# A change to a kernel

A Trainium2 kernel in raw Bass. Each change is traced through the code before it is run; then its result is given, and at the end why.

## The inputs

The reference program's inputs, by name, type and shape:

~~~text
x: float32 [50000, 128]
src: int32 [25000]
dst: int32 [25000]
L0_gnn_W1: float32 [128, 256]
L0_gnn_b1: float32 [256]
L0_gnn_W2: float32 [256, 128]
L0_gnn_b2: float32 [128]
L1_gnn_W_msg: float32 [128, 128]
L1_gnn_b_msg: float32 [128]
L1_gnn_W_att: float32 [256, 1]
L1_gnn_b_att: float32 [1]
L1_gnn_W_ih: float32 [384, 128]
L1_gnn_b_ih: float32 [384]
L1_gnn_W_hh: float32 [384, 128]
L1_gnn_b_hh: float32 [384]
L1_gnn_gamma: float32 [128]
L1_gnn_beta: float32 [128]
~~~

## The kernel

This version passes the check below. Parts that the changes do not touch are left out, as marked.

~~~python
from contextlib import ExitStack
import concourse.bass as bass
import numpy as np
from concourse import mybir
N = 50000
E = 25000
D = 128
P = 128
J = 4
GN = J * P
NG = -(-N // GN)
NP = NG * GN
NT = NG * J
TAIL = N - (NG - 1) * GN
U = 4
KEPT = 58
FREE = NG - KEPT
FIRST_COLS = 7 * J
PAIRS = 5
STEPPED = 2
OH_SLOTS = 2
ET = -(-E // P)
BATCHES = ET // (2 * PAIRS)
REST = ET // 2 - BATCHES * PAIRS
EP = ET * P
EL = EP + P
DM = D + 2
FAST_COLS = ((0, 128), (128, 192), (320, 192))
W = len(FAST_COLS)
WT = W * NG
WIDE = 2 * P
BACK = max(at % P for at, n in FAST_COLS)
LATE = NG - 4
GATES_OF_SLOT = [len(range(first, LATE + 2, 4)) for first in (4, 2)]
GATES = sum(GATES_OF_SLOT)
OWN_ROWS = NG - 2
AD_CHUNKS = [min(P, NT - at) for at in range(0, NT, P)]
NOWHERE = 1000.0
PAD_DST = 65535
SKIP = 1 << 20
SURE = 1e30
LN_EPS = 1e-5
BN_EPS = 1e-5
ALU = mybir.AluOpType
ACT = mybir.ActivationFunctionType
AX_X = mybir.AxisListType.X
# ... lines 47 to 58 left out
def tiles_of(at, n):
    return range(at // P, -(-(at + n) // P))
SLOW = Mode([(P * j, P) for j in range(J)], P, [(0, P)] * J, [[(j, 0)] for j in range(J)], 1)
FAST = Mode(FAST_COLS, WIDE, [(at - P * tiles_of(at, n)[0], P * len(tiles_of(at, n))) for at, n in FAST_COLS],
            [[(w, P * (j - tiles_of(at, n)[0])) for w, (at, n) in enumerate(FAST_COLS) if j in tiles_of(at, n)] for j in range(J)], W)
class Group:
    def __init__(self, i, c, kept=None, unroll=U):
        self.i, self.c, self.unroll = i, c, unroll
        self.index = i * unroll + c
        self.fixed = isinstance(i, int)
        self.kept = self.index >= FREE if self.fixed else kept
    def slot(self, k):
        return self.c % k
    def done(self):
        return self.i * self.unroll + (self.c + 1)
    def freed(self, k):
        return self.i * self.unroll + (self.c + 1 - k)
    def pair(self):
        return self.i * (self.unroll // 2) + self.c // 2
    def gate_early(self):
        return self.c % 2 == 0 and not (self.fixed and not 2 <= self.index < LATE + 2)
    def gate(self):
        return self.i * (self.unroll // 2) + self.c // 2
    def gate_slot(self):
        return self.c // 2 % 2
    def gate_dma(self):
        return 16 * (self.i * (self.unroll // 4) + (self.c // 2 - 1) // 2 + 1)
    def gate_dma_freed(self):
        return 16 * (self.i * (self.unroll // 4) + (self.c // 2 - 1) // 2)
    def pairs(self):
        return self.i * (self.unroll // 2) + (self.c + 1) // 2
    def dma(self, k, n=1):
        return self.i * (16 * n * (self.unroll // k)) + 16 * n * (self.c // k + 1)
    def dma_freed(self, k, n=1):
        return self.i * (16 * n * (self.unroll // k)) + 16 * n * (self.c // k)
class Turn(Group):
    def __init__(self, i, c):
        super().__init__(i, c, unroll=8)
        self.turn = self.index
    def quads(self):
        return self.i * 2 + (self.c // 4 + 1)
    def quads_freed(self):
        return self.i * 2 + (self.c // 4 - 1)
    def half(self):
        return self.c // 4 % 2
    def closes(self):
        return self.c % 4 == 3 or self.fixed and self.turn == NG - 1
    def by_dve(self):
        return self.c % 8 == 7 or self.fixed and self.turn >= SHARED_FROM and self.c % 2 == 1
# ... lines 108 to 115 left out
    def in_quad(self):
        return [Turn(self.i, self.c - back) for back in range(self.c % 4, -1, -1)]
    def before(self):
        return Turn(self.i, self.c - 8)
def turn_at(turn):
    return Turn(*divmod(turn, 8))
SHARED_FROM = NG - 8
Y_FIRST = 6
PAIRS_READ = FREE // 2
PAIRS_ALL = NG // 2
def last_stage_pairs():
    read, held = 0, 0
    for q in range(PAIRS_ALL):
        if ((2 * q + 1) * PAIRS_READ + PAIRS_ALL) // (2 * PAIRS_ALL) > read:
            yield read, read
            read += 1
        else:
            yield PAIRS_READ + held, None
            held += 1
LAST_PAIRS = list(last_stage_pairs())
def groups_of_slot(u, k):
    return len(range(u, NG, k))
def wait_all_dmas(eng, slots, n=1, groups=NG):
    for u, sem in enumerate(slots):
        eng.wait_ge(sem, 16 * n * len(range(u, groups, len(slots))))
def wait(eng, sem, value):
    if isinstance(value, int) and value <= 0:
        return
    eng.wait_ge(sem, value)
def in_register(eng, value):
    return value if isinstance(value, int) else eng.to_reg(value)
def run_pass(eng, step, lag, kept_only=False, unroll=U):
    def at(i, u, kept=None):
        def group_of(stage_lag):
            g = Group(i, u - stage_lag, kept, unroll)
            return None if g.fixed and not (FREE if kept_only else 0) <= g.index < NG else g
        return group_of
    first, border, last = -(-(lag + unroll) // unroll), FREE // unroll, NG // unroll
    if not kept_only:
        for t in range(first * unroll):
            step(at(t // unroll, t % unroll))
        with eng.Fori(first, border) as i:
            for u in range(unroll):
                step(at(i, u, False))
    for t in range(border * unroll, (border + first) * unroll):
        step(at(t // unroll, t % unroll))
    with eng.Fori(border + first, last) as i:
        for u in range(unroll):
            step(at(i, u, True))
    for t in range(last * unroll, NG + lag):
        step(at(t // unroll, t % unroll))
def run_turns(eng, step, lag):
    def at(i, u):
        def turn_of(stage_lag):
            t = Turn(i, u - stage_lag) if not isinstance(i, int) else turn_at(i * 8 + u - stage_lag)
            return None if t.fixed and not 0 <= t.turn < NG else t
        return turn_of
    first, last = -(-(lag + 8) // 8), NG // 8 - 1
    for t in range(first * 8):
        step(at(t // 8, t % 8))
    with eng.Fori(first, last) as i:
        for u in range(8):
            step(at(i, u))
    for t in range(last * 8, NG + lag):
        step(at(t // 8, t % 8))
def build_gnn(nc, x, xT, src, dst, w1, b1, w2, b2, wmsg, bmsg, watt, batt, wih, bih, whh, bhh, gamma, beta, out):
    ctx = ExitStack()
    with ctx:
        def sb(name, shape, dt=F32):
            return ctx.enter_context(nc.sbuf_tensor(name, shape, dt))
        def sem(name):
            return ctx.enter_context(nc.semaphore(name))
        def sems(name, k):
            return [sem(f"{name}{u}") for u in range(k)]
        XP = nc.dram_tensor("XP", [NG // 2, P, 2, J * D], F32).ap()
        G2 = nc.dram_tensor("G2", [NG // 2, P, 2, J * D], F32).ap()
        MT = nc.dram_tensor("MT", [NG // 2, P, 2, J * DM], F32).ap()
        SUM = nc.dram_tensor("SUM", [NG // 2, P, 2, J * D], F32).ap()
        SUMM = nc.dram_tensor("SUMM", [NG // 2, P, 2, J * DM], F32).ap()
        OWN = nc.dram_tensor("OWN", [NG, P, J * D], F32).ap()
        YT = nc.dram_tensor("YT", [NG // 2, P, 2, GN], F32).ap()
        HT = nc.dram_tensor("HT", [FREE // 2, P, 2, GN], F32).ap()
        HN = nc.dram_tensor("HN", [FREE, P, GN], F32).ap()
        HR = nc.dram_tensor("HR", [NG, P, GN], F32).ap()
        AD = nc.dram_tensor("AD", [NG, J, P], F32).ap()
        DQ = nc.dram_tensor("DQ", [NG, J, P], F32).ap()
# ... lines 202 to 208 left out
        def group_of_table(table, g):
            return table[bass.ds(g.index, 1)].rearrange("a p n -> (a p) n")
        def half_of_pair(table, g):
            return table[bass.ds(g.pair(), 1), :, g.c % 2:g.c % 2 + 1, :].rearrange("a p b n -> (a p) (b n)")
        def pair_of_table(table, pair):
            return table[pair:pair + 1].rearrange("a p b n -> (a p) (b n)")
        def row_of_group(table, g):
            return table[bass.ds(g.index, 1)].rearrange("a j p -> a (j p)").to_broadcast([P, GN])
        bank = [ctx.enter_context(nc.psum_tensor(f"bank{b}", [P, 512], F32)) for b in range(8)]
# ... lines 218 to 220 left out
        after = sb("after", [P, P])
# ... lines 222 to 237 left out
        ROWI = sb("ROWI", [P, WT], I32)
        LOC = sb("LOC", [P, J * NG])
        WD = sb("WD", [P, J * NG])
        DINV = sb("DINV", [P, NT])
        DSQ = sb("DSQ", [P, NT])
        slow_i = sb("slow_i", [P, 1], I32)
        def several(name, n, shape, dt=F32):
            return [sb(f"{name}{u}", shape, dt) for u in range(n)]
# ... lines 246 to 270 left out
        bn = sb("bn", [P, 8])
# ... lines 272 to 278 left out
        keep = sb("keep", [P, KEPT * GN])
        def kept(g, at=0, n=GN):
            return keep[:, bass.ds((g.index - FREE) * GN + at, n)]
# ... lines 282 to 290 left out
        def early(name, shape, dt=F32):
            return first_steps.enter_context(nc.sbuf_tensor(name, shape, dt))
# ... lines 293 to 333 left out
        pages = [room[:, at:at + n] for at, n in zip(page_at, page_of)][::-1]
        def pairs_from(page, n):
            return [room[:, page_at[page] + 2 * k * GN:page_at[page] + 2 * (k + 1) * GN] for k in range(n)]
        def halves(rows):
            return [pair[:, u * GN:(u + 1) * GN] for pair in rows for u in range(2)]
        def names(*counts):
            left = iter(pages)
            return [[next(left)[:, 0:GN] for _ in range(n)] for n in counts]
# ... lines 342 to 345 left out
        n_gr = [page[:, 0:GN] for page in pages[16:18]]
        AD_ALL = DSQ
        c_y, c_ad, c_h, c_hn, c_a, c_r, c_z, c_t, (c_sq,) = names(4, 4, 4, 4, 2, 2, 2, 2, 1)
        c_sg = pages[25:27]
        c_gr = (pages[27][:, 0:GN], w12_sb[:])
        (o_t,) = names(4)
        o_ys, o_hs, o_os = pairs_from(12, 2) + pairs_from(20, 2), pairs_from(16, 2), pairs_from(4, 4)
        o_y, o_h, o_o = halves(o_ys), halves(o_hs), halves(o_os)
        loaded = sem("loaded")
        w_loaded = sem("w_loaded")
        consts = sem("consts")
        oh_ready = sem("oh_ready")
        oh_used = sem("oh_used")
        steps_ready = sem("steps_ready")
# ... lines 360 to 375 left out
        x_in, s_st = sems("x_in", 4), sems("s_st", 4) + sems("sst_oiny", 4)
# ... lines 377 to 383 left out
        n_in, n_yst, n_mst = own_st, sems("n_yst", 4), sems("mst_ost", 8)
# ... lines 385 to 387 left out
        c_iny, c_ina, h_in = sems("c_iny", 4), sems("c_ina", 4), sems("h_in", 4)
        c_sgs, c_oh, c_agg, c_aT, c_pr, c_pz, c_pi, c_rs, c_zs, c_t1, c_t2, c_ns, c_ds, c_zd, c_hh, c_sqs = (
            sem("c_" + k) for k in "sg oh agg aT pr pz pi rs zs t1 t2 ns d zd hh sqs".split())
        n_gp, gr_copied, gr_moved = a_agg, a_gs, a_st[0:2]
        bn_v, bn_r, bn_ok = sem("bn_v"), sem("bn_r"), sem("bn_ok")
        o_dve = a_trc
        o_iny, o_st = sems("o_iny", 4), n_mst[0:4]
        o_q, o_tr, o_s6, o_sd, o_dq, o_var, o_root, o_rs, o_oo = (sem("o_" + k) for k in "q tr s6 sd dq var root rs oo".split())
        def rows_stored(k):
            return 16 * groups_of_slot(k, 4)
        W_LOADS = 15
        CONSTS = 15
        ROUND = 16 * FREE // 4
        HELD = FREE // 2
        ALL = NG // 2
        s_in = x_in + [ad_st]
        X_ROUND = 16 * HELD // 5
        def scaled_stored(k):
            return 16 * len(range(k, ALL, 5)) if k < 5 else 0
        def wait_scaled_stored(eng):
            for k in range(5):
                eng.wait_ge(s_st[k], scaled_stored(k))
        def wait_written(eng, g):
            if g.by_dve():
                wait(eng, o_dve, g.written_by_dve() + NG)
            else:
                wait(eng, o_oo, g.written_by_act())
        def wait_bank_written(eng, g):
            if not (g.fixed and g.turn < 8):
                wait_written(eng, g.before())
        def messages_stored(k):
            return 16 * len(range(k, NG, 8))
        def general_clear(sp, n, table, width, stored):
            flag = sp.value_load(slow_i[0:1, 0:1], min_val=0, max_val=1)
            with sp.If(flag > 0):
                stored()
                sp.wait_ge(gen["tables"], 2 + 4 * (n + 1))
                with sp.Fori(0, ALL) as q:
                    for half in range(2):
                        sp.dma_start(table[bass.ds(q, 1), :, half:half + 1, :].rearrange("a p b n -> (a p) (b n)"), zeros[:, 0:J * width])\
                          .then_inc(gen["clear"], 16)
            stored()
# ... lines 430 to 451 left out
        def general_act(act):
            q = gen
            with act.Fori(0, ET) as t:
                act.wait_ge(q["msg"], t + 1)
                nc.scalar.activation(e_att[:, 1:2], e_att[:, 0:1], ACT.Sigmoid).then_inc(q["att"], 1)
        def general_tensor(pe, n, width):
            q = gen
            with pe.Fori(0, ET) as t:
                pe.wait_ge(q["idx"], t + (n * ET + 1))
                nc.tensor.transpose(bank[5][:, 0:P], e_col[:], ident[:]).then_inc(q["colT"], 1)
                pe.wait_ge(q["same"], t + (n * ET + 1))
                nc.tensor.matmul(bank[6][:, 0:width], e_same[:], e_msg[:, 0:width], start=True, stop=True).then_inc(q["prod"], 1)
# ... lines 464 to 503 left out
        def _(sp):
# ... lines 505 to 540 left out
            def conv(group_of):
                if g := group_of(0):
                    k = g.slot(2)
                    wait(sp, a_own, g.freed(2))
                    sp.dma_start(a_xt[k], group_of_table(xT, g)).then_inc(a_xin[k], 16)
                    sp.dma_start(a_dq[k], row_of_group(DQ, g)).then_inc(a_xin[k], 16)
                if (g := group_of(0)) and not g.kept:
                    k = g.slot(4)
                    wait(sp, a_xbs, g.index if g.fixed and g.index < 4 else g.freed(4))
                    sp.dma_start(a_x[k], half_of_pair(x, g)).then_inc(x_in[k], 16)
                if g := group_of(6):
                    k = g.slot(4)
                    wait(sp, a_gs, g.done())
                    sp.dma_start(half_of_pair(G2, g), a_g[k]).then_inc(a_st[k], 16)
                    wait(sp, a_rs, g.done())
                    sp.dma_start(group_of_table(OWN, g), a_r[k]).then_inc(own_st[k], 16)
            def conv_stored():
                wait_all_dmas(sp, a_st)
                wait_all_dmas(sp, own_st)
# ... lines 560 to 607 left out
            def gru(group_of):
                if g := group_of(0):
                    k = g.slot(4)
                    if not (g.fixed and g.index < 4):
                        wait(sp, c_sgs, g.freed(4))
                        sp.dma_start(c_ad[k], row_of_group(AD, g)).then_inc(c_ina[k], 16)
                    if g.gate_early():
                        wait(sp, gr_copied, NG + GATES + g.gate() - 2)
                        sp.dma_start(c_gr[g.gate_slot()], group_of_table(HR, g)).then_inc(gr_moved[g.gate_slot()], 16)
                if g := group_of(2):
                    k = g.slot(4)
                    wait(sp, c_ds, g.freed(4))
                    wait(sp, c_pz, g.freed(4))
                    if not (g.fixed and g.index < 2):
                        sp.dma_start(c_y[k], half_of_pair(YT, g)).then_inc(c_iny[k], 16)
                    if not g.kept:
                        wait(sp, c_t1, g.freed(4))
                        sp.dma_start(c_hn[k], group_of_table(HN, g)).then_inc(h_in[k], 16)
                if (g := group_of(7)) and not g.kept:
                    k = g.slot(4)
                    wait(sp, c_hh, g.done())
                    sp.dma_start(half_of_pair(HT, g), c_h[k]).then_inc(h_st[k], 16)
            run_pass(sp, gru, 7)
            wait_all_dmas(sp, h_st, 2, FREE)
            sp.wait_ge(c_sqs, FREE)
            for q in range(PAIRS_ALL + 7):
                if q < PAIRS_ALL:
                    pair, read = LAST_PAIRS[q]
                    if q == 2:
                        sp.wait_ge(c_sgs, NG)
                    if q >= 4:
                        sp.wait_ge(o_tr, 2 * (q - 4) + 2)
                    if read is not None:
                        if read >= 2:
                            sp.wait_ge(o_tr, 2 * LAST_PAIRS.index((read - 2, read - 2)) + 2)
                        sp.dma_start(o_hs[read % 2], pair_of_table(HT, pair)).then_inc(h_in[read % 2], 16)
                    sp.dma_start(o_ys[q % 4], pair_of_table(YT, pair)).then_inc(o_iny[q % 4], 16)
                if q >= 7:
                    done = q - 7
                    for turn in (2 * done, 2 * done + 1):
                        wait_written(sp, turn_at(turn))
                    sp.dma_start(pair_of_table(out, LAST_PAIRS[done][0]), o_os[done % 4]).then_inc(o_st[done % 4], 16)
            for k in range(4):
                sp.wait_ge(o_st[k], messages_stored(k) + 16 * len(range(k, PAIRS_ALL, 4)))
        @block.gpsimd
        def _(pool):
            exact = dict(allow_small_or_imprecise_dtypes=True)
            nc.gpsimd.iota(col_h[:], [[1, NT], [0, 2]], base=0, channel_multiplier=0, **exact).then_inc(consts, 1)
            nc.gpsimd.iota(col_s[:], [[1, NT + 1]], base=-1, channel_multiplier=0, **exact).then_inc(consts, 1)
            nc.gpsimd.iota(bound_c[:, 0:1], [[0, 1]], base=FAST_COLS[0][0], channel_multiplier=GN, **exact).then_inc(consts, 1)
            nc.gpsimd.iota(bound_c[:, 1:2], [[0, 1]], base=FAST_COLS[1][0], channel_multiplier=GN, **exact).then_inc(consts, 1)
            nc.gpsimd.iota(bound_c[:, 2:3], [[0, 1]], base=FAST_COLS[2][0], channel_multiplier=GN, **exact).then_inc(consts, 1)
            nc.gpsimd.iota(bound_r[:, 0, :], [[GN, NG]], base=FAST_COLS[0][0], channel_multiplier=0, **exact).then_inc(consts, 1)
            nc.gpsimd.iota(bound_r[:, 1, :], [[GN, NG]], base=FAST_COLS[1][0], channel_multiplier=0, **exact).then_inc(consts, 1)
            nc.gpsimd.iota(bound_r[:, 2, :], [[GN, NG]], base=FAST_COLS[2][0], channel_multiplier=0, **exact).then_inc(consts, 1)
            nc.gpsimd.memset(ones[:], 1.0).then_inc(consts, 1)
            nc.gpsimd.iota(iota_b[:], [[1, BACK + WIDE]], base=-BACK, channel_multiplier=0, **exact).then_inc(consts, 1)
            nc.gpsimd.iota(part_n[:], [[0, 1]], base=0, channel_multiplier=1, **exact).then_inc(consts, 1)
            nc.gpsimd.memset(win_one[:], 1.0).then_inc(consts, 1)
            for w, (at, n) in enumerate(FAST_COLS):
                last = nc.gpsimd.memset(inside_c[:, w:w + 1], float(n))
# ... lines 669 to 715 left out
            def norm_rows_stored():
                wait_all_dmas(pool, n_yst)
                wait_all_dmas(pool, n_mst)
                pool.wait_ge(n_agg, NG)
            pool.wait_ge(ready, 1)
            pool.wait_ge(dinv_ready, 5)
            for part, rows in enumerate(AD_CHUNKS):
                nc.gpsimd.dma_start(dq_rows[part * P:part * P + rows, :], spare[3][0:rows, part * P:(part + 1) * P]).then_inc(dq_st, 16)
            pool.wait_ge(dq_st, 16 * len(AD_CHUNKS))
            gathers(0, xp_rows, SUM, sum_rows, D, a_agg, scaled_rows_stored)
            gathers(1, g2_rows, SUM, sum_rows, D, n_agg, conv_rows_stored)
            gathers(2, mt_rows, SUMM, summ_rows, DM, c_agg, norm_rows_stored)
            pool.wait_ge(bn_ok, 2)
            for turn in range(NG):
                g = turn_at(turn)
                pair, read = LAST_PAIRS[turn // 2]
                if read is None:
                    h = kept(turn_at(2 * pair + turn % 2))
                else:
                    h = o_h[read % 2 * 2 + turn % 2]
                    pool.wait_ge(h_in[read % 2], ROUND + 16 * (read // 2 + 1))
                wait(pool, o_tr, g.freed(4))
                nc.gpsimd.tensor_scalar(o_t[g.slot(4)], h, bn[:, 5:6], bn[:, 6:7], ALU.mult, ALU.add).then_inc(o_q, 1)
        @block.scalar
        def _(act):
            act.wait_ge(consts, 2)
            act.wait_ge(oh_ready, 1)
            for n in range(BATCHES):
                slot = n % OH_SLOTS
# ... lines 745 to 779 left out
            def conv(group_of):
                if g := group_of(3):
                    k = g.slot(2)
                    wait(act, a_out, g.freed(2))
                    wait(act, a_hid, g.done())
                    for h, rows in enumerate((a_h0, a_h1)):
                        last = nc.scalar.activation(rows[k], bank[2 + 2 * k + h][:], ACT.Relu, bias=b1_sb[:, h:h + 1])
                    last.then_inc(a_relu, 1)
                if g := group_of(4):
                    k = g.slot(4)
                    wait(act, a_out, g.done())
                    wait(act, a_st[k], g.dma_freed(4))
                    for j in range(J):
                        own = slice(j * D, (j + 1) * D)
                        last = nc.scalar.activation(a_g[k][:, own], bank[6 + g.slot(2)][:, own], ACT.Copy,
                                                    scale=DINV[:, bass.ds(g.index * J + j, 1)])
                    last.then_inc(a_gs, 1)
            def conv_stored():
                wait_all_dmas(act, a_st)
                wait_all_dmas(act, own_st)
# ... lines 800 to 834 left out
            def norm_end():
                late = [Group(index // 8, index % 8, unroll=8) for index in range(LATE, NG)]
                hidden(late[0])
                wait_all_dmas(act, h_st, 1, FREE)
                act.wait_ge(n_adt, 1)
                nc.scalar.activation(n_h[3], bank[3][:], ACT.Copy).then_inc(n_ad, 1)
                reset_gate(late[0])
                for g in late[1:]:
                    hidden(g)
                nc.scalar.activation(p_q[0][:, 0:1], eps_sb[:, 0:1], ACT.Sigmoid)
                wait_all_dmas(act, n_yst)
                wait_all_dmas(act, n_mst)
                wait_all_dmas(act, h_st, 1, FREE)
                for k in range(2):
                    act.wait_ge(gr_moved[k], rows_stored(k) + 16 * GATES_OF_SLOT[k])
            def gru(group_of, mode):
                if g := group_of(4):
                    k = g.slot(2)
                    wait(act, c_pz, g.done())
                    wait(act, c_zd, g.freed(2))
                    nc.scalar.activation(c_z[k], bank_z[k][:], ACT.Sigmoid, bias=brz_sb[:, 1:2]).then_inc(c_zs, 1)
                if g := group_of(4):
                    k = g.slot(2)
                    wait(act, c_t2, g.done())
                    nc.scalar.activation(c_t[k], c_t[k], ACT.Tanh, bias=bih_sb[:, 2:3]).then_inc(c_ns, 1)
                if g := group_of(2):
                    k = g.slot(2)
                    wait(act, c_agg, g.done())
                    wait(act, c_pz, g.freed(2))
                    nc.scalar.activation(c_a[k], bank[k][:], ACT.Copy).then_inc(c_aT, 1)
                if g := group_of(3):
                    k = g.slot(2)
                    wait(act, c_pr, g.done())
                    wait(act, c_hh, g.freed(2))
                    nc.scalar.activation(c_r[k], bank_r[k][:], ACT.Sigmoid, bias=brz_sb[:, 0:1]).then_inc(c_rs, 1)
                if g := group_of(0):
                    k = g.slot(4)
                    wait(act, c_ina[k], g.dma(4))
                    wait(act, landed[k], mode.gathered(2, g))
                    wait(act, c_oh, g.freed(2))
                    for w, (at, n) in enumerate(mode.cols):
                        last = nc.scalar.activation(c_sg[g.slot(2)][:, at:at + n], c_ad[k][:, at:at + n], ACT.Sigmoid,
                                                    bias=gath[k][:, w, D:D + 1])
                    last.then_inc(c_sgs, 1)
                if (g := group_of(2)) and g.gate_early():
                    k = g.gate_slot()
                    wait(act, gr_moved[k], rows_stored(k) + 16 * GATES_OF_SLOT[k] + g.gate_dma())
                    nc.scalar.activation(bank_r[0][:], c_gr[k], ACT.Copy).then_inc(gr_copied, 1)
                if g := group_of(5):
                    k = g.slot(4)
                    if g.fixed and g.index == NG - 1:
                        nc.scalar.activation(p_q[0][:, 0:1], eps_sb[:, 0:1], ACT.Sqrt)
                    wait(act, c_hh, g.done())
                    wait(act, c_sqs, g.done() - 1)
                    n = TAIL if g.fixed and g.index == NG - 1 else GN
                    nc.scalar.activation(c_sq[:, 0:n], kept(g, 0, n) if g.kept else c_h[k], ACT.Square,
                                         accum_out=hsq[:, bass.ds(g.index, 1)]).then_inc(c_sqs, 1)
            def batch_root():
                act.wait_ge(bn_v, 1)
                nc.scalar.activation(bn[:, 3:4], bn[:, 2:3], ACT.Sqrt, bias=eps_sb[:, 1:2]).then_inc(bn_r, 1)
                act.wait_ge(c_hh, NG)
                wait_all_dmas(act, h_st, 2, FREE)
            def final(turn_of):
                if (g := turn_of(0)) and g.closes():
                    k = g.half()
                    wait(act, o_var, g.quads())
                    nc.scalar.activation(p_q[k][:], p_v[k][:], ACT.Sqrt, bias=eps_sb[:, 0:1], scale=1.0 / D).then_inc(o_root, 1)
                if (g := turn_of(4)) and not g.by_dve():
                    k = g.slot(8)
                    wait(act, o_rs, g.quads())
                    wait(act, o_st[k // 2], g.dma_freed(8) + messages_stored(k // 2))
                    for j in range(J):
                        m = g.slot(4) * J + j
                        last = nc.scalar.activation(o_o[k][:, j * D:(j + 1) * D], bank[k][:, j * D:(j + 1) * D], ACT.Identity,
                                                    bias=p_m[k // 4][:, m:m + 1], scale=p_r[k // 4][:, m:m + 1])
                    last.then_inc(o_oo, 1)
            with act.If(flag > 0):
                run_pass(act, conv, 4)
                conv_stored()
                run_pass(act, norm, 6, unroll=8)
                norm_end()
                general_act(act)
                run_pass(act, lambda group_of: gru(group_of, SLOW), 5)
                batch_root()
                run_turns(act, final, 4)
            with act.If(flag < 1):
                run_pass(act, conv, 4)
                conv_stored()
                run_pass(act, norm, 6, unroll=8)
                norm_end()
                run_pass(act, lambda group_of: gru(group_of, FAST), 5)
                batch_root()
                run_turns(act, final, 4)
        @block.vector
        def _(dve):
            count = [0]
            def link(ins):
                count[0] += 1
                ins.then_inc(dchain, 1)
# ... lines 934 to 1110 left out
            def conv_stored():
                wait_all_dmas(dve, a_st)
                wait_all_dmas(dve, own_st)
# ... lines 1114 to 1181 left out
            def norm_stored():
                wait_all_dmas(dve, n_yst)
                wait_all_dmas(dve, n_mst)
                wait_all_dmas(dve, h_st, 1, FREE)
                dve.wait_ge(n_hk, NG)
            def gru(group_of, mode):
                if g := group_of(1):
                    wait(dve, c_sgs, g.done())
                    wait(dve, c_agg, g.freed(2))
                    for w, (at, n) in enumerate(mode.cols):
                        last = nc.vector.scalar_tensor_tensor(onehot[g.slot(2)][:, at:at + n], iota_b[:, BACK:BACK + n],
                                                              column(LOC, g, w), c_sg[g.slot(2)][:, at:at + n],
                                                              ALU.is_equal, ALU.mult)
                    last.then_inc(c_oh, 1)
                if g := group_of(3):
                    k = g.slot(2)
                    wait(dve, c_rs, g.done())
                    if not g.kept:
                        wait(dve, h_in[g.slot(4)], g.dma(4))
                    nc.vector.scalar_tensor_tensor(c_t[k], kept(g) if g.kept else c_hn[g.slot(4)], bhh_sb[:, 2:3], c_r[k],
                                                   ALU.add, ALU.mult).then_inc(c_t1, 1)
                    wait(dve, c_t1, g.done())
                    wait(dve, c_pi, g.done())
                    nc.vector.tensor_tensor(c_t[k], c_t[k], bank_n[k][:], ALU.add).then_inc(c_t2, 1)
                if g := group_of(4):
                    k = g.slot(2)
                    n = TAIL if g.fixed and g.index == NG - 1 else GN
                    y, t, d, z = (rows[:, 0:n] for rows in (c_y[g.slot(4)], c_t[k], c_r[k], c_z[k]))
                    wait(dve, c_ns, g.done())
                    nc.vector.scalar_tensor_tensor(d, y, -1.0, t, ALU.add, ALU.subtract).then_inc(c_ds, 1)
                    wait(dve, c_ds, g.done())
                    wait(dve, c_zs, g.done())
                    nc.vector.tensor_tensor(d, d, z, ALU.mult).then_inc(c_zd, 1)
                    wait(dve, c_zd, g.done())
                    if not g.kept:
                        wait(dve, h_st[g.slot(4)], g.dma_freed(4) + ROUND)
                        wait(dve, c_sqs, g.freed(4))
                    h = kept(g, 0, n) if g.kept else c_h[g.slot(4)]
                    nc.vector.scalar_tensor_tensor(h, d, 1.0, t, ALU.mult, ALU.add,
                                                   accum_out=hsum[:, bass.ds(g.index, 1)]).then_inc(c_hh, 1)
                    if n < GN:
                        nc.vector.memset(kept(g, n, GN - n), 0.0)
            def batch_map():
                dve.wait_ge(c_sqs, NG)
                dve.wait_ge(c_hh, NG)
                nc.vector.tensor_reduce(bn[:, 0:1], hsum[:], AX_X, ALU.add)
                link(nc.vector.tensor_reduce(bn[:, 1:2], hsq[:], AX_X, ALU.add))
                link(nc.vector.scalar_tensor_tensor(bn[:, 4:5], bn[:, 0:1], -1.0 / N, bn[:, 0:1], ALU.mult, ALU.mult))
                link(nc.vector.tensor_tensor(bn[:, 4:5], bn[:, 4:5], bn[:, 1:2], ALU.add))
                nc.vector.tensor_scalar(bn[:, 2:3], bn[:, 4:5], 0.0, 1.0 / N, ALU.max, ALU.mult).then_inc(bn_v, 1)
                nc.vector.tensor_scalar(bn[:, 7:8], bn[:, 0:1], -1.0 / N, None, ALU.mult)
                dve.wait_ge(bn_r, 1)
                link(nc.vector.reciprocal(bn[:, 4:5], bn[:, 3:4]))
                link(nc.vector.tensor_tensor(bn[:, 5:6], gb_sb[:, 0:1], bn[:, 4:5], ALU.mult))
                nc.vector.scalar_tensor_tensor(bn[:, 6:7], bn[:, 5:6], bn[:, 7:8], gb_sb[:, 1:2], ALU.mult, ALU.add).then_inc(bn_ok, 1)
                wait_all_dmas(dve, h_st, 2, FREE)
            def final(turn_of):
# ... lines 1239 to 1244 left out
                if (m := turn_of(3)) and m.closes():
                    k = m.half()
                    wait(dve, o_s6, m.done())
                    for turn in Turn(m.i, m.c // 4 * 4 + 3).in_quad()[2:]:
                        wait_bank_written(dve, turn)
                    part = [pst6[k][:, :, n:n + 1].rearrange("p j a -> p (j a)") for n in range(6)]
                    nc.vector.tensor_tensor(p_d[k][:], part[1], part[4], ALU.subtract).then_inc(o_sd, 1)
# ... lines 1252 to 1257 left out
                if (e := turn_of(4)) and e.closes():
# ... lines 1259 to 1262 left out
                    nc.vector.scalar_tensor_tensor(p_m[k][:], p_s[k][:], -0.5, p_r[k][:], ALU.mult, ALU.mult).then_inc(o_rs, 1)
                    by_dve = [turn for turn in e.in_quad() if turn.by_dve()]
                    if by_dve:
                        wait(dve, o_rs, e.quads())
                    for turn in by_dve:
                        u = turn.slot(8)
                        wait(dve, o_st[u // 2], turn.dma_freed(8) + messages_stored(u // 2))
                        for j in range(J):
                            n = turn.slot(4) * J + j
                            last = nc.vector.tensor_scalar(o_o[u][:, j * D:(j + 1) * D], bank[u][:, j * D:(j + 1) * D],
                                                           p_r[k][:, n:n + 1], p_m[k][:, n:n + 1], ALU.mult, ALU.add)
                        last.then_inc(o_dve, 1)
            chained = count[0]
            with dve.If(flag > 0):
                general_tables()
                general_vector(dve, 0, D)
# ... lines 1279 to 1281 left out
                conv_stored()
                run_pass(dve, lambda group_of: norm(group_of, SLOW), 8, unroll=8)
                general_vector(dve, 2, DM)
                norm_stored()
                run_pass(dve, lambda group_of: gru(group_of, SLOW), 4)
                batch_map()
                run_turns(dve, final, 4)
            count[0] = chained
            with dve.If(flag < 1):
                wait_scaled_stored(dve)
                run_pass(dve, lambda group_of: conv(group_of, FAST), 5)
                conv_stored()
                run_pass(dve, lambda group_of: norm(group_of, FAST), 8, unroll=8)
                norm_stored()
                run_pass(dve, lambda group_of: gru(group_of, FAST), 4)
                batch_map()
                run_turns(dve, final, 4)
        @block.tensor
        def _(pe):
            pe.wait_ge(coarse, 1)
            pe.wait_ge(consts, CONSTS)
            for w in range(W):
                last = nc.tensor.matmul(bank[1][0:NG, w:w + 1], ended[:, w, :], ones[:, 0:1], start=True, stop=True)
# ... lines 1305 to 1324 left out
            nc.tensor.matmul(bank[7][:, 0:D], ones[:], wm_sb[:], start=True, stop=True)
            nc.tensor.matmul(bank[7][:, D:D + 2], ones[:], watt_sb[:], start=True, stop=True).then_inc(fold_steps, 1)
            pe.wait_ge(held_steps, 1)
            nc.tensor.matmul(bank[5][:, 0:1], ones[0:NG, :], held[0:NG, :], start=True, stop=True).then_inc(held_steps, 1)
# ... lines 1329 to 1379 left out
            def conv_begin():
                pe.wait_ge(s_half, ALL - HELD)
                wait_scaled_stored(pe)
                busy(8, 7, 3 * D)
# ... lines 1384 to 1431 left out
            def norm_end():
                late = [Group(index // 8, index % 8, unroll=8) for index in range(LATE, NG)]
                pe.wait_ge(n_trc, NG)
                recurrent(late[0])
                pe.wait_ge(n_mc, NG)
                for q, rows in enumerate(AD_CHUNKS):
                    last = nc.tensor.transpose(bank[3][0:rows, q * P:(q + 1) * P], AD_ALL[:, q * P:q * P + rows], ident[:])
                last.then_inc(n_adt, 1)
                reset_gate(late[0])
                for g in late[1:]:
                    recurrent(g)
            def gru(group_of, mode):
                g = group_of(0)
                if g and g.fixed and g.index == 0 and mode is FAST:
                    pe.wait_ge(n_ad, 1)
                    for k in range(2):
                        pe.wait_ge(c_iny[k], 16)
                        nc.tensor.matmul(bank_r[k][:], whh_sb[:, 0:D], c_y[k], start=True, stop=False)
                        nc.tensor.matmul(bank_z[k][:], whh_sb[:, D:2 * D], c_y[k], start=True, stop=False)
                if g := group_of(3):
                    k = g.slot(2)
                    y, a = c_y[g.slot(4)], c_a[k]
                    early_part = mode is FAST and g.fixed and g.index < 2
                    wait(pe, c_iny[g.slot(4)], g.dma(4))
                    if g.gate_early():
                        wait(pe, gr_copied, NG + GATES + g.gate())
                    else:
                        wait(pe, c_rs, g.freed(2))
                        if not early_part:
                            nc.tensor.matmul(bank_r[k][:], whh_sb[:, 0:D], y, start=True, stop=False)
                    wait(pe, c_aT, g.done())
                    nc.tensor.matmul(bank_r[k][:], wc_sb[:, 0:D], a, start=False, stop=True, skip_group_check=g.gate_early()).then_inc(c_pr, 1)
                    wait(pe, c_t2, g.freed(2))
                    nc.tensor.matmul(bank_n[k][:], wc_sb[:, 2 * D:3 * D], a, start=True, stop=True).then_inc(c_pi, 1)
                    wait(pe, c_zs, g.freed(2))
                    if not early_part:
                        nc.tensor.matmul(bank_z[k][:], whh_sb[:, D:2 * D], y, start=True, stop=False)
                    nc.tensor.matmul(bank_z[k][:], wc_sb[:, D:2 * D], a, start=False, stop=True).then_inc(c_pz, 1)
                if g := group_of(1):
                    k = g.slot(2)
                    wait(pe, c_aT, g.freed(2))
                    wait(pe, c_oh, g.done())
                    wait(pe, landed[g.slot(4)], mode.gathered(2, g))
                    for w, (at, n) in enumerate(mode.cols):
                        last = nc.tensor.matmul(bank[k][:, at:at + n], gath[g.slot(4)][:, w, 0:D], onehot[k][:, at:at + n],
                                                start=True, stop=True)
                    last.then_inc(c_agg, 1)
                    if g.fixed and g.index == 0:
                        busy(4, 7, 3 * D)
            def gru_end():
                for gates in (c_aT, c_rs, c_t1, c_t2, c_zs):
                    pe.wait_ge(gates, NG)
                for turn in range(Y_FIRST):
                    pe.wait_ge(o_iny[turn // 2], 16)
                    turned(bank[turn], o_y[turn], True)
            def turned(out_bank, rows, first):
                for j in range(J):
                    tile = slice(j * P, (j + 1) * P)
                    last = nc.tensor.matmul(out_bank[:, tile], rows[:, tile], ident[:], is_transpose=True,
                                            start=first and j == 0, stop=not first and j == J - 1, skip_group_check=True)
                return last
            def final(turn_of):
                if g := turn_of(1):
                    k = g.slot(8)
                    out_bank = bank[k]
                    wait(pe, o_iny[k // 2], g.dma(8))
                    wait_bank_written(pe, g)
                    if not (g.fixed and g.turn < Y_FIRST):
                        turned(out_bank, o_y[k], True)
                    wait(pe, o_q, g.done())
                    turned(out_bank, o_t[g.slot(4)], False).then_inc(o_tr, 1)
            with pe.If(flag > 0):
                general_tensor(pe, 0, D)
                run_pass(pe, lambda group_of: conv(group_of, SLOW), 3)
                pe.wait_ge(a_gs, NG)
                general_tensor(pe, 1, D)
                run_pass(pe, lambda group_of: norm(group_of, SLOW), 6, unroll=8)
                norm_end()
                pe.wait_ge(n_hk, NG)
                general_tensor(pe, 2, DM)
                run_pass(pe, lambda group_of: gru(group_of, SLOW), 3)
                gru_end()
                run_turns(pe, final, 1)
            with pe.If(flag < 1):
                conv_begin()
                run_pass(pe, lambda group_of: conv(group_of, FAST), 3)
                pe.wait_ge(a_gs, NG)
                run_pass(pe, lambda group_of: norm(group_of, FAST), 6, unroll=8)
                norm_end()
                pe.wait_ge(n_hk, NG)
                run_pass(pe, lambda group_of: gru(group_of, FAST), 3)
                gru_end()
                run_turns(pe, final, 1)
_INS = ["x", "xT", "src", "dst", "W1", "b1", "W2", "b2", "W_msg", "b_msg", "W_att", "b_att", "W_ih", "b_ih", "W_hh", "b_hh", "gamma", "beta"]
def kernel(**inputs):
    import concourse.bacc as bacc
    from concourse.bass_utils import run_bass_kernel_spmd
    a = {k.split("gnn_")[-1]: np.asarray(v) for k, v in inputs.items()}
    x = np.zeros((NP, D), a["x"].dtype)
    x[:N] = a["x"]
    xT = np.ascontiguousarray(x.reshape(NG, GN, D).transpose(0, 2, 1))
    x = np.ascontiguousarray(x.reshape(NG // 2, 2, J, P, D).transpose(0, 3, 1, 2, 4)).reshape(NG // 2, P, 2, J * D)
    src, dst = np.zeros(EL, a["src"].dtype), np.full(EL, PAD_DST, a["dst"].dtype)
    src[:E], dst[:E] = a["src"], a["dst"]
    def columns(v):
        return np.ascontiguousarray(v.reshape(-1, P).T)
    arrays = {
        "x": x, "xT": xT, "src": src, "dst": dst, "W1": a["W1"], "b1": columns(a["b1"]), "W2": a["W2"], "b2": a["b2"],
        "W_msg": a["W_msg"], "b_msg": a["b_msg"], "W_att": a["W_att"], "b_att": a["b_att"],
        "W_ih": np.ascontiguousarray(a["W_ih"].T), "b_ih": columns(a["b_ih"]),
        "W_hh": np.ascontiguousarray(a["W_hh"].T), "b_hh": columns(a["b_hh"]),
        "gamma": columns(a["gamma"]), "beta": columns(a["beta"]),
    }
    nc = bacc.Bacc("TRN2", target_bir_lowering=False, num_devices=1)
    args = [nc.dram_tensor(f"in_{k}", arrays[k].shape, mybir.dt.from_np(arrays[k].dtype), kind="ExternalInput").ap() for k in _INS]
    result = nc.dram_tensor("out_y", [NG // 2, P, 2, J * D], F32, kind="ExternalOutput").ap()
    build_gnn(nc, *args, result)
    r = run_bass_kernel_spmd(nc, [{f"in_{k}": np.ascontiguousarray(arrays[k]) for k in _INS}], core_ids=[0])
    y = r.results[0]["out_y"].reshape(NG // 2, P, 2, J, D).transpose(0, 2, 3, 1, 4).reshape(NP, D)
    return np.ascontiguousarray(y[:N])
~~~

## The check

Each version is built for the chip and then run in the instruction-level simulator with its race detector on. The run must end, and the outputs must be finite and agree with the reference within bounds. A version can fail by a data race, a semaphore race, a deadlock, NaN or inf, wrong values, a read of memory that it has not written, or a refusal by the build. The simulator fills memory that was never written with NaN and refuses most reads of bytes that still belong to an earlier tile.

## Change 1, to the kernel above

~~~diff
--- before.py
+++ after.py
@@ -133,6 +133,8 @@
             yield PAIRS_READ + held, None
             held += 1
 LAST_PAIRS = list(last_stage_pairs())
+Y_SLOTS = 7
+H_SLOTS = 4
 def groups_of_slot(u, k):
     return len(range(u, NG, k))
 def wait_all_dmas(eng, slots, n=1, groups=NG):
@@ -164,20 +166,13 @@
             step(at(i, u, True))
     for t in range(last * unroll, NG + lag):
         step(at(t // unroll, t % unroll))
-def run_turns(eng, step, lag):
-    def at(i, u):
+def run_turns(step, lag):
+    def at(turn):
         def turn_of(stage_lag):
-            t = Turn(i, u - stage_lag) if not isinstance(i, int) else turn_at(i * 8 + u - stage_lag)
-            return None if t.fixed and not 0 <= t.turn < NG else t
+            return turn_at(turn - stage_lag) if 0 <= turn - stage_lag < NG else None
         return turn_of
-    first, last = -(-(lag + 8) // 8), NG // 8 - 1
-    for t in range(first * 8):
-        step(at(t // 8, t % 8))
-    with eng.Fori(first, last) as i:
-        for u in range(8):
-            step(at(i, u))
-    for t in range(last * 8, NG + lag):
-        step(at(t // 8, t % 8))
+    for turn in range(NG + lag):
+        step(at(turn))
 def build_gnn(nc, x, xT, src, dst, w1, b1, w2, b2, wmsg, bmsg, watt, batt, wih, bih, whh, bhh, gamma, beta, out):
     ctx = ExitStack()
     with ctx:
@@ -349,8 +344,14 @@
         c_sg = pages[25:27]
         c_gr = (pages[27][:, 0:GN], w12_sb[:])
         (o_t,) = names(4)
-        o_ys, o_hs, o_os = pairs_from(12, 2) + pairs_from(20, 2), pairs_from(16, 2), pairs_from(4, 4)
-        o_y, o_h, o_o = halves(o_ys), halves(o_hs), halves(o_os)
+        o_ys = pairs_from(12, 2) + pairs_from(20, 2) + pairs_from(0, 1) + pairs_from(10, 1) + pairs_from(8, 1)
+        o_hs = pairs_from(16, 2) + pairs_from(4, 2)
+        o_y = halves(o_ys)
+        def states_of_pair(q):
+            pair, read = LAST_PAIRS[q]
+            return keep[:, (2 * pair - FREE) * GN:(2 * pair - FREE + 2) * GN] if read is None else o_hs[read % H_SLOTS]
+        def state_of_turn(turn):
+            return states_of_pair(turn // 2)[:, turn % 2 * GN:(turn % 2 + 1) * GN]
         loaded = sem("loaded")
         w_loaded = sem("w_loaded")
         consts = sem("consts")
@@ -391,7 +392,7 @@
         n_gp, gr_copied, gr_moved = a_agg, a_gs, a_st[0:2]
         bn_v, bn_r, bn_ok = sem("bn_v"), sem("bn_r"), sem("bn_ok")
         o_dve = a_trc
-        o_iny, o_st = sems("o_iny", 4), n_mst[0:4]
+        o_iny, o_st, o_kept_st = sems("o_iny", 4), n_mst[0:4], n_mst[4:8]
         o_q, o_tr, o_s6, o_sd, o_dq, o_var, o_root, o_rs, o_oo = (sem("o_" + k) for k in "q tr s6 sd dq var root rs oo".split())
         def rows_stored(k):
             return 16 * groups_of_slot(k, 4)
@@ -415,6 +416,14 @@
         def wait_bank_written(eng, g):
             if not (g.fixed and g.turn < 8):
                 wait_written(eng, g.before())
+        y_in = o_iny + x_in[0:3]
+        def y_landed(q):
+            before = 0 if q % Y_SLOTS < 4 else X_ROUND + ROUND
+            return before + 16 * (q // Y_SLOTS + 1)
+        def h_landed(read):
+            return ROUND + 16 * (read // H_SLOTS + 1)
+        def read_stored(read):
+            return messages_stored(read % H_SLOTS) + 16 * (read // H_SLOTS + 1)
         def messages_stored(k):
             return 16 * len(range(k, NG, 8))
         def general_clear(sp, n, table, width, stored):
@@ -630,25 +639,37 @@
             run_pass(sp, gru, 7)
             wait_all_dmas(sp, h_st, 2, FREE)
             sp.wait_ge(c_sqs, FREE)
-            for q in range(PAIRS_ALL + 7):
+            for q in range(PAIRS_ALL + 9):
                 if q < PAIRS_ALL:
                     pair, read = LAST_PAIRS[q]
                     if q == 2:
                         sp.wait_ge(c_sgs, NG)
-                    if q >= 4:
-                        sp.wait_ge(o_tr, 2 * (q - 4) + 2)
+                    if q == 4:
+                        sp.wait_ge(c_oh, NG)
+                        sp.wait_ge(gr_copied, NG + 2 * GATES)
+                    if q == 5:
+                        sp.wait_ge(c_pz, NG)
+                    if q == 6:
+                        sp.wait_ge(c_hh, NG)
+                    if q >= Y_SLOTS:
+                        sp.wait_ge(o_tr, 2 * (q - Y_SLOTS) + 2)
+                    sp.dma_start(o_ys[q % Y_SLOTS], pair_of_table(YT, pair)).then_inc(y_in[q % Y_SLOTS], 16)
                     if read is not None:
-                        if read >= 2:
-                            sp.wait_ge(o_tr, 2 * LAST_PAIRS.index((read - 2, read - 2)) + 2)
-                        sp.dma_start(o_hs[read % 2], pair_of_table(HT, pair)).then_inc(h_in[read % 2], 16)
-                    sp.dma_start(o_ys[q % 4], pair_of_table(YT, pair)).then_inc(o_iny[q % 4], 16)
-                if q >= 7:
-                    done = q - 7
+                        if read == 2:
+                            sp.wait_ge(c_hh, NG)
+                        if read >= H_SLOTS:
+                            sp.wait_ge(o_st[read % H_SLOTS], read_stored(read - H_SLOTS))
+                        sp.dma_start(o_hs[read % H_SLOTS], pair_of_table(HT, pair)).then_inc(h_in[read % H_SLOTS], 16)
+                if q >= 9:
+                    done = q - 9
                     for turn in (2 * done, 2 * done + 1):
                         wait_written(sp, turn_at(turn))
-                    sp.dma_start(pair_of_table(out, LAST_PAIRS[done][0]), o_os[done % 4]).then_inc(o_st[done % 4], 16)
+                    pair, read = LAST_PAIRS[done]
+                    sp.dma_start(pair_of_table(out, pair), states_of_pair(done))\
+                      .then_inc(o_kept_st[pair % 4] if read is None else o_st[read % H_SLOTS], 16)
             for k in range(4):
-                sp.wait_ge(o_st[k], messages_stored(k) + 16 * len(range(k, PAIRS_ALL, 4)))
+                sp.wait_ge(o_st[k], messages_stored(k) + 16 * len(range(k, PAIRS_READ, 4)))
+                sp.wait_ge(o_kept_st[k], messages_stored(4 + k) + 16 * len([pair for pair in range(PAIRS_READ, PAIRS_ALL) if pair % 4 == k]))
         @block.gpsimd
         def _(pool):
             exact = dict(allow_small_or_imprecise_dtypes=True)
@@ -729,13 +750,10 @@
             for turn in range(NG):
                 g = turn_at(turn)
                 pair, read = LAST_PAIRS[turn // 2]
-                if read is None:
-                    h = kept(turn_at(2 * pair + turn % 2))
-                else:
-                    h = o_h[read % 2 * 2 + turn % 2]
-                    pool.wait_ge(h_in[read % 2], ROUND + 16 * (read // 2 + 1))
+                if read is not None:
+                    pool.wait_ge(h_in[read % H_SLOTS], h_landed(read))
                 wait(pool, o_tr, g.freed(4))
-                nc.gpsimd.tensor_scalar(o_t[g.slot(4)], h, bn[:, 5:6], bn[:, 6:7], ALU.mult, ALU.add).then_inc(o_q, 1)
+                nc.gpsimd.tensor_scalar(o_t[g.slot(4)], state_of_turn(turn), bn[:, 5:6], bn[:, 6:7], ALU.mult, ALU.add).then_inc(o_q, 1)
         @block.scalar
         def _(act):
             act.wait_ge(consts, 2)
@@ -902,10 +920,9 @@
                 if (g := turn_of(4)) and not g.by_dve():
                     k = g.slot(8)
                     wait(act, o_rs, g.quads())
-                    wait(act, o_st[k // 2], g.dma_freed(8) + messages_stored(k // 2))
                     for j in range(J):
                         m = g.slot(4) * J + j
-                        last = nc.scalar.activation(o_o[k][:, j * D:(j + 1) * D], bank[k][:, j * D:(j + 1) * D], ACT.Identity,
+                        last = nc.scalar.activation(state_of_turn(g.turn)[:, j * D:(j + 1) * D], bank[k][:, j * D:(j + 1) * D], ACT.Identity,
                                                     bias=p_m[k // 4][:, m:m + 1], scale=p_r[k // 4][:, m:m + 1])
                     last.then_inc(o_oo, 1)
             with act.If(flag > 0):
@@ -916,7 +933,7 @@
                 general_act(act)
                 run_pass(act, lambda group_of: gru(group_of, SLOW), 5)
                 batch_root()
-                run_turns(act, final, 4)
+                run_turns(final, 4)
             with act.If(flag < 1):
                 run_pass(act, conv, 4)
                 conv_stored()
@@ -924,7 +941,7 @@
                 norm_end()
                 run_pass(act, lambda group_of: gru(group_of, FAST), 5)
                 batch_root()
-                run_turns(act, final, 4)
+                run_turns(final, 4)
         @block.vector
         def _(dve):
             count = [0]
@@ -1266,10 +1283,9 @@
                         wait(dve, o_rs, e.quads())
                     for turn in by_dve:
                         u = turn.slot(8)
-                        wait(dve, o_st[u // 2], turn.dma_freed(8) + messages_stored(u // 2))
                         for j in range(J):
                             n = turn.slot(4) * J + j
-                            last = nc.vector.tensor_scalar(o_o[u][:, j * D:(j + 1) * D], bank[u][:, j * D:(j + 1) * D],
+                            last = nc.vector.tensor_scalar(state_of_turn(turn.turn)[:, j * D:(j + 1) * D], bank[u][:, j * D:(j + 1) * D],
                                                            p_r[k][:, n:n + 1], p_m[k][:, n:n + 1], ALU.mult, ALU.add)
                         last.then_inc(o_dve, 1)
             chained = count[0]
@@ -1285,7 +1301,7 @@
                 norm_stored()
                 run_pass(dve, lambda group_of: gru(group_of, SLOW), 4)
                 batch_map()
-                run_turns(dve, final, 4)
+                run_turns(final, 4)
             count[0] = chained
             with dve.If(flag < 1):
                 wait_scaled_stored(dve)
@@ -1295,7 +1311,7 @@
                 norm_stored()
                 run_pass(dve, lambda group_of: gru(group_of, FAST), 4)
                 batch_map()
-                run_turns(dve, final, 4)
+                run_turns(final, 4)
         @block.tensor
         def _(pe):
             pe.wait_ge(coarse, 1)
@@ -1482,7 +1498,7 @@
                 for gates in (c_aT, c_rs, c_t1, c_t2, c_zs):
                     pe.wait_ge(gates, NG)
                 for turn in range(Y_FIRST):
-                    pe.wait_ge(o_iny[turn // 2], 16)
+                    pe.wait_ge(y_in[turn // 2], y_landed(turn // 2))
                     turned(bank[turn], o_y[turn], True)
             def turned(out_bank, rows, first):
                 for j in range(J):
@@ -1494,10 +1510,10 @@
                 if g := turn_of(1):
                     k = g.slot(8)
                     out_bank = bank[k]
-                    wait(pe, o_iny[k // 2], g.dma(8))
+                    pe.wait_ge(y_in[g.turn // 2 % Y_SLOTS], y_landed(g.turn // 2))
                     wait_bank_written(pe, g)
                     if not (g.fixed and g.turn < Y_FIRST):
-                        turned(out_bank, o_y[k], True)
+                        turned(out_bank, o_y[g.turn % (2 * Y_SLOTS)], True)
                     wait(pe, o_q, g.done())
                     turned(out_bank, o_t[g.slot(4)], False).then_inc(o_tr, 1)
             with pe.If(flag > 0):
@@ -1511,7 +1527,7 @@
                 general_tensor(pe, 2, DM)
                 run_pass(pe, lambda group_of: gru(group_of, SLOW), 3)
                 gru_end()
-                run_turns(pe, final, 1)
+                run_turns(final, 1)
             with pe.If(flag < 1):
                 conv_begin()
                 run_pass(pe, lambda group_of: conv(group_of, FAST), 3)
@@ -1521,7 +1537,7 @@
                 pe.wait_ge(n_hk, NG)
                 run_pass(pe, lambda group_of: gru(group_of, FAST), 3)
                 gru_end()
-                run_turns(pe, final, 1)
+                run_turns(final, 1)
 _INS = ["x", "xT", "src", "dst", "W1", "b1", "W2", "b2", "W_msg", "b_msg", "W_att", "b_att", "W_ih", "b_ih", "W_hh", "b_hh", "gamma", "beta"]
 def kernel(**inputs):
     import concourse.bacc as bacc
~~~

### Trace

1. Hunks in order.
   - `Y_SLOTS = 7` and `H_SLOTS = 4` are added.
   - `run_turns` loses its engine argument and its `Fori`. It now unrolls `NG + lag` steps with fixed `Turn` objects.
   - `o_ys` grows to 7 pairs and `o_hs` to 4. `o_os`, `o_h` and `o_o` go. `states_of_pair` and `state_of_turn` make the output overwrite the state.
   - `o_kept_st = n_mst[4:8]` joins `o_st = n_mst[0:4]`.
   - `y_in`, `y_landed`, `h_landed` and `read_stored` are added.
   - The SP tail loop has lag 9, new waits, stores from the state buffers, and a new final drain.
   - Pool reads `state_of_turn`.
   - ACT and DVE write there and lose their `o_st` waits.
   - PE waits on `y_in` and indexes `o_y` modulo 14.
   - The `run_turns` calls are updated.

2. Constants. NG = 98 and FREE = 40. `PAIRS_READ` = 20 and `PAIRS_ALL` = 49. LATE = 94, and GATES = 23 + 24 = 47. `ROUND` = 160 and `X_ROUND` = 16·20//5 = 64.

3. `LAST_PAIRS` by hand, testing `((2q+1)*20 + 49)//98 > read`:
   - q=0: 69//98 = 0, so kept pair 20.
   - q=1: 109//98 = 1, so read 0.
   - q=2 and q=3: 1, kept.
   - q=4: 229//98 = 2, so read 1.
   - q=5: 2, kept.
   - q=6: 309//98 = 3, so read 2.
   - q=9: 429//98 = 4, so read 3.
   - q=11: 509//98 = 5, so read 4.
   - q=12: 549//98 = 5, kept.
   - q=13: 589//98 = 6, so read 5.

4. Do unrolled turns change the indices? `turn_at(turn)` gives `Turn(turn//8, turn%8)` with `fixed` true, which is the form the old prologue used. `by_dve` can now see `turn >= SHARED_FROM` (90) everywhere, but the old epilogue began at turn step 88, so those late turns were already fixed. Every visible call drops the engine argument. `written_by_act` and `written_by_dve` are left out and are not judged.

5. Are the new Y slots free when loaded? The length of `pages` is left out. With 28 pages (the count the printed names need), page p of `room` is `pages[27-p]`.
   - `pairs_from(0, 1)` is then `c_gr[0]` and `c_sg[1]`. At q=4 SP waits `c_oh >= NG` and `gr_copied >= NG + 2 * GATES` = 192. The last gate is index 94, so the copies reach 98 + 47 + 47 = 192, and the value is attainable.
   - `pairs_from(10, 1)` is `c_a`, last read by the matmul that increments `c_pz`. q=5 waits `c_pz >= NG`.
   - `pairs_from(8, 1)` is `c_r`, used until `c_hh`. q=6 waits `c_hh >= NG`.
   - `pairs_from(4, 2)` is `c_z` and `c_t`. Read 2, at q=6, waits `c_hh >= NG`.

   On that page count these lines close the reuse.

6. Do the `x_in` counts agree? The conv loads put 10 groups on each of four semaphores, so 160, and the scaling loads over five add 4 each, so 64. `y_landed` therefore starts at 224 for slots 4 to 6, matching `X_ROUND + ROUND`. Slots 0 to 3 use `o_iny` from 0. PE waits `y_landed(turn // 2)` on the same slot that SP increments, and slot reuse waits `o_tr >= 2 * (q - 7) + 2`. No mismatch shows.

7. Is overwriting the state safe against Pool's read? Pool reads `state_of_turn(turn)` and increments `o_q`. PE waits `o_q` before `o_tr`, statistics follow `o_tr`, and ACT or DVE writes only after `o_rs`. The chain runs through semaphores, so the write follows the read. The operands are legal: Pool touches SBUF only, while ACT and DVE read the PSUM bank and write SBUF.

8. Can ACT write a read slot before its earlier store has finished? SP reloads `o_hs[read % 4]` only after `wait_ge(o_st[read % H_SLOTS], read_stored(read - H_SLOTS))`, and Pool waits `h_landed(read)`. That closes the removed `o_st` waits, provided SP's wait can be met. The SP program order decides that.

9. SP order within one trip: the block `if q < PAIRS_ALL` comes first (Y load, then the state load with its wait). Only afterwards comes `if q >= 9`, which issues the store for `done = q - 9`.
   - Read 4, q=11: it waits `o_st[0] >= messages_stored(0) + 16`. Read 0 sits at q=1, so its store is issued at trip 10. That is one trip earlier, so the wait can be met.
   - Read 5, q=13: it waits `o_st[1] >= read_stored(1)`. `messages_stored(1)` = 16·len(range(1, 98, 8)) = 16·13 = 208, so the target is 224. Read 1 sits at q=4, and its store is issued when `done = 4`, that is at q = 13, in the second block of the same trip.

10. Could anything else lift `o_st[1]` from 208 to 224? `o_st[1]` is `n_mst[1]`. Its message stores total 208, the value that `wait_all_dmas(..., n_mst)` waits for by `len(range(1, 98, 8))` under the eight slots. Kept-pair stores go to `n_mst[4:8]`. Among the stores issued by trips 9 to 12 (`done` 0 to 3), only `done` 1 is a read pair, and it goes to `o_st[0]`. So `o_st[1]` stays at 208 when SP reaches the wait.

11. Does SP reach that point? Trip 13's Y load waits `o_tr >= 2*6 + 2` = 14, so turns up to 13 must be transposed. Their banks need turns up to 5 written, and those writes no longer wait on any store. Pairs 0 to 12 are already loaded. `done` 0 to 3 need turns 0 to 7, available from loaded data. SP therefore proceeds to trip 13 and then blocks ahead of the only instruction that could release it. The Trainium skill's hang page lists an unsatisfiable set of semaphore waits as a hang cause.

12. Remaining places. The final drain counts are 5 stores on each `o_st`, and kept pairs 20 to 48 divide by `pair % 4`, consistent with the increments. With SP stopped, later Y pairs never load, so PE, Pool, DVE and ACT stall as well. No branch avoids trip 13, since the SP tail is static.

13. Weighing: the self-wait at q=13 holds on every schedule, and the buffer-reuse checks before it showed no race on the printed lines. The expected first failure is a deadlock on SP, waiting for `o_st[1]` to reach 224 while it stays at 208.

Verdict before the run: it deadlocks (chance of passing: 3 in 100).

### Result

The version deadlocked.

~~~text
DeadlockException: Deadlock detected!
simulate(): machine quiescent with 25 timeline(s) still parked — deadlock:
  core 0 I-12100: parked on SemWait { wait: SyncWait { sync_type: semaphore, id: 250, ant_name: Some("o_var"), wait_mode: sem_ge_imm, wait_value: Some(7), wait_reg: None }, receive_overhead_ns: 8 }
  core 0 I-2138: parked on SemWait { wait: SyncWait { sync_type: semaphore, id: 180, ant_name: Some("mst_ost1"), wait_mode: sem_ge_imm, wait_value: Some(224), wait_reg: None }, receive_overhead_ns: 0 }
  core 0 I-22743: parked on SemWait { wait: SyncWait { sync_type: semaphore, id: 246, ant_name: Some("o_tr"), wait_mode: sem_ge_imm, wait_value: Some(27), wait_reg: None }, receive_overhead_ns: 11 }
[cut]
~~~

## Trying a fix

Steps 9 to 11 found it: `mst_ost1` parked at 224 is `o_st[1]` at trip 13. Reads four apart are only 9 trips apart at trips 13, 18, 40 and 45; a store lag of 8 serves all four. `o_tr` 27 and `o_var` 7 follow.

~~~diff
--- before.py
+++ after.py
@@ -640,5 +640,5 @@
             wait_all_dmas(sp, h_st, 2, FREE)
             sp.wait_ge(c_sqs, FREE)
-            for q in range(PAIRS_ALL + 9):
+            for q in range(PAIRS_ALL + 8):
                 if q < PAIRS_ALL:
                     pair, read = LAST_PAIRS[q]
@@ -661,6 +661,6 @@
                             sp.wait_ge(o_st[read % H_SLOTS], read_stored(read - H_SLOTS))
                         sp.dma_start(o_hs[read % H_SLOTS], pair_of_table(HT, pair)).then_inc(h_in[read % H_SLOTS], 16)
-                if q >= 9:
-                    done = q - 9
+                if q >= 8:
+                    done = q - 8
                     for turn in (2 * done, 2 * done + 1):
                         wait_written(sp, turn_at(turn))
~~~

With lag 8 the store of the slot's previous read is issued at least one trip before the reload waits for it. All 49 stores are still issued. A store's turns need their whole quad and likely a few turns more, while pairs up to eight later are already loaded, so no new cycle shows. The remaining risk is a fault past turn 26, in left-out statistics lines or the unrolled turns, that the deadlock hid. Chance of passing: 88 in 100.

The patched version passed the check.

The run confirms that a lag of 8 lets every wait in the tail be met in the simulator; the patched version was not run on a chip. The patch cures the fault. It gives up one trip of the change's run-ahead before each store. Putting the store block above the load block, with lag 9 kept, is another place, not run. "`o_tr` 27 and `o_var` 7 follow" rests on left-out lines in part.

## Why change 1 failed

The rule comes from the code: on one in-order instruction stream, a wait placed ahead of the sole increment that can meet it is never met. The Trainium skill's hang page counts unsatisfiable waits among the causes of a hang, so a chip would hang too (not run). Before the change SP's tail never waited on `o_st` until its final drain: state loads waited on `o_tr`, and stores left from separate `o_os` buffers, whose reuse ACT and DVE guarded.

The trace in hindsight. Step 9 decided it, with step 10 showing that nothing else raises `o_st[1]` from 208. Step 6 is false in "`y_landed` therefore starts at 224": 224 is `before`, and the first value is 240. Step 12 is right that the engines stall and that Y pairs after 13 never load, but that is not what stalls them first: trip 13 issues its Y load before the wait. The first missing load is read 5's state, for which Pool waits on `h_in[1]` at 192. Step 5 assumed 28 pages, and step 6 took the scaling loads from `X_ROUND`; both rest on left-out lines. The failing run does not reach the end of the tail, but the patched version, which keeps the same buffers and targets, passes.

To carry over. When a load in a software-pipelined queue gains a wait on an earlier store from the same queue, compare the smallest trip distance between the two users of the slot with the store's lag: here the load precedes the store within a trip, so a distance of 9 needs a lag below 9.
